# A change to a kernel

A Trainium2 kernel in Tile. Each change is traced through the code before it is run; then its result is given, and at the end why.

## The inputs

The reference program's inputs, by name, type and shape:

~~~text
x: float32 [1, 384, 192, 192]
L0_conv_w_qkv: float32 [1152, 384]
L0_conv_b_qkv: float32 [1152]
L0_conv_w_dw: float32 [1152, 1, 3, 3]
L0_conv_b_dw: float32 [1152]
L0_conv_w_proj: float32 [384, 384]
L0_conv_b_proj: float32 [384]
L0_conv_temperature: float32 [8, 1, 1]
L0_conv_a1: float32 [1]
L0_conv_a2: float32 [1]
L0_conv_a3: float32 [1]
L0_conv_a4: float32 [1]
L1_conv_w0: float32 [384, 1, 13, 13]
L1_conv_w1: float32 [384, 1, 5, 5]
L1_conv_w2: float32 [384, 1, 7, 7]
L1_conv_w3: float32 [384, 1, 5, 5]
L1_conv_w4: float32 [384, 1, 3, 3]
L1_conv_w5: float32 [384, 1, 3, 3]
L1_conv_w6: float32 [384, 1, 3, 3]
L1_conv_bn0: float32 [4, 384]
L1_conv_bn1: float32 [4, 384]
L1_conv_bn2: float32 [4, 384]
L1_conv_bn3: float32 [4, 384]
L1_conv_bn4: float32 [4, 384]
L1_conv_bn5: float32 [4, 384]
L1_conv_bn6: float32 [4, 384]
~~~

## The kernel

This version passes the check below. Parts that the changes do not touch are left out, as marked.

~~~python
from contextlib import ExitStack
import concourse.bass as bass
import concourse.tile as tile
from concourse import mybir
from concourse._compat import with_exitstack
F32 = mybir.dt.float32
AF = mybir.ActivationFunctionType
ALU = mybir.AluOpType
AX = mybir.AxisListType
PSUM = bass.MemoryType.PSUM
DRAM = bass.MemoryType.DRAM
P = 128
C = 384
NJ = C // P
H = W = 192
HW = H * W
HS = WS = 96
NG = 32
HEADS = 8
CH = C // HEADS
NPR = HEADS // 2
P2 = 2 * CH
KEEP = (CH // 2, CH * 2 // 3, CH * 3 // 4, CH * 4 // 5)
BRANCHES = ((5, 1), (7, 1), (5, 2), (3, 3), (3, 4), (3, 5))
K0 = 13
PAD = K0 // 2
NS = 112
UQ = 4
MR = H // UQ
BR, BC = 8, 16
NT, NBQ = H // BR, W // BC
NQ = MR + 3
NGR = 5
CC = 8
NE = 4
ME = MR // NE
TE = NT // NE
WP = W + 16
ZS = 24 * BC
NL = P2 // NJ
PLACES = [
# ... lines 42 to 46 left out
def tile_attn_then_large_kernel_conv(ctx: ExitStack, tc: tile.TileContext, a: dict, out: bass.AP):
    nc = tc.nc
    x = a["x"]
    const = ctx.enter_context(tc.tile_pool(name="const", bufs=1))
    dram = ctx.enter_context(tc.tile_pool(name="dram", bufs=1, space=DRAM))
    sums = dram.tile([C, HS * WS], F32, name="sums")
    pds = [dram.tile([2, P, HS // 2 * WS], F32, name=f"pd{j}") for j in range(NJ)]
    zds = [dram.tile([P, UQ * 32, ZS], F32, name=f"zd{j}") for j in range(NJ)]
    KX = BC - 1 + K0 + 32 - K0
    wfd = dram.tile([C, KX * K0], F32, name="wfd")
    ident = const.tile([P, P], F32, name="ident")
    GY = 2 * P // (C // NG)
    NY = (GY + 1) * (C // NG) - 2 * P
    gm = const.tile([P, NJ, NG], F32, name="gm")
    gmt = const.tile([NG, C + P], F32, name="gmt")
    shift = const.tile([P, NJ], F32, name="shift")
    def rsqrt(pool, v, eps, name):
        shape = list(v.shape)
        ve = pool.tile(shape, F32, name=f"{name}_ve")
        nc.vector.tensor_scalar(ve, v, eps, None, ALU.add)
        r = pool.tile(shape, F32, name=f"{name}_r")
        nc.scalar.activation(r, ve, AF.Sqrt)
        yield
        nc.vector.reciprocal(r, r)
        t = pool.tile(shape, F32, name=f"{name}_t")
        nc.vector.tensor_mul(t, r, r)
        nc.vector.tensor_mul(t, t, ve)
        nc.vector.tensor_scalar(t, t, -0.5, 1.5, ALU.mult, ALU.add)
        nc.vector.tensor_mul(r, r, t)
        return r
    def group_stats(pool, psum, mv, name, gw, terms, outs, apart=False):
        ks = [k for k, _ in terms]
        own = slice(ks[0], ks[-1] + 1)
        nk = mv.shape[1]
        def mean_of(r):
            ps = psum.tile([NG, 1], F32, tag="gs", name=f"{name}_ps")
            for k in ks:
                nc.tensor.matmul(ps, lhsT=gw[:, k, :], rhs=r[:, k, 0:1], start=(k == ks[0]), stop=(k == ks[-1]))
            return ps
        ps = mean_of(mv)
        mean = pool.tile([NG, 1], F32, name=f"{name}_mean")
        yield
        nc.vector.tensor_copy(mean, ps)
        yield
        pb = psum.tile([P, nk, 1], F32, tag="gs", name=f"{name}_pb")
        for k, j in terms:
            nc.tensor.matmul(pb[:, k], lhsT=gmt[:, j * P : (j + 1) * P], rhs=mean, start=True, stop=True)
        s = pool.tile([P, nk, 1], F32, name=f"{name}_s")
        if apart:
            yield
        nc.vector.tensor_sub(s[:, own], mv[:, own, 0:1], pb[:, own])
        nc.vector.tensor_mul(s[:, own], s[:, own], s[:, own])
        nc.vector.tensor_add(s[:, own], s[:, own], mv[:, own, 1:2])
        yield
        if not apart:
            yield
        pv = mean_of(s)
        var = pool.tile([NG, 1], F32, name=f"{name}_var")
        if apart:
            yield
        nc.vector.tensor_copy(var, pv)
        r = yield from rsqrt(pool, var, 1e-5, name)
        sb = pool.tile([NG, 2], F32, name=f"{name}_sb")
        nc.vector.tensor_copy(sb[:, 0:1], r)
        nc.vector.scalar_tensor_tensor(sb[:, 1:2], mean, -1.0, r, ALU.mult, ALU.mult)
        yield
        if not apart:
            yield
        pc = psum.tile([P, NJ, 2], F32, tag="gs", name=f"{name}_pc")
        for j in outs:
            nc.tensor.matmul(pc[:, j], lhsT=gmt[:, j * P : (j + 1) * P], rhs=sb, start=True, stop=True)
        return pc
    def in_one(gen):
        while True:
            try:
                next(gen)
            except StopIteration as e:
                return e.value
    R = 4
    NB = HS // R
    SR = 2
    ctx_x = ExitStack()
    ax = ctx_x.enter_context(tc.tile_pool(name="ax", bufs=4, side="right"))
    xts = {}
    def load(B, sb):
        row0 = (B % NB * R + sb * SR) * 2
        xt = ax.tile([P, NJ, 2 * SR * W], F32, tag="xt", name=f"xt_{B}_{sb}")
        nc.sync.dma_start(
            out=xt,
            in_=x[:, row0 * W : (row0 + 2 * SR) * W].rearrange("(j p) n -> p j n", p=P),
        )
        xts[B, sb] = xt
    gn0 = const.tile([P, NJ, 2], F32, name="gn0")
    mv0 = const.tile([P, NJ, 2], F32, name="mv0")
    mvx = const.tile([P, 6, 2], F32, name="mvx")
    BY_ACT = (4, 7, 10, 13, 16, 19)
    PART = len(BY_ACT) * R / HS
    PARTS = (1 - PART, PART)
    terms = [(0, 0), (1, 0), (2, NJ), (3, 1), (4, 1), (5, 2)]
    ctx_v, ctx_a, ctx_qk = ExitStack(), ExitStack(), ExitStack()
    vpool = ctx_v.enter_context(tc.tile_pool(name="vpool", bufs=1))
    v = vpool.tile([P, NJ, HS, WS], F32, name="v")
    ssq = vpool.tile([P, 2 * NJ, NB], F32, name="ssq")
    bd = vpool.tile([P, NPR, P], F32, name="bd")
    aq = ctx_a.enter_context(tc.tile_pool(name="aq", bufs=1))
    NM = 3 * NJ
    nqk = 2 * NJ
    bq = aq.tile([P, NM], F32, name="bq")
    wd = aq.tile([P, NM, 9], F32, name="wd")
    bdw = aq.tile([P, NM], F32, name="bdw")
    wqk = aq.tile([P, NJ, 2 * C], F32, name="wqk")
    wqkv = a["wqkvT"].rearrange("(j p) o -> p j o", p=P)
    gps = ctx_a.enter_context(tc.tile_pool(name="gram", bufs=1, space=PSUM))
    gram = gps.tile([2 * CH, NPR, 2 * CH], F32, name="gram")
    qkvps = ctx_a.enter_context(tc.tile_pool(name="qkvps", bufs=2, space=PSUM))
    free = v.rearrange("p j h w -> p (j h w)")
    ZQ = 32 * NJ // NB
    FB = R * 2 * W
    HB = FB // 2
    NKEEP = 2
    EARLY = [(B, m) for B in range(6) for m in range(NJ)]
    LATE = 2
    o = 3 * ZQ * K0 * BC + 7 * BC
    kept = {}
    for j in range(2):
        for b in range(EARLY[-1][0] + 1 - NKEEP):
            kept[j, b] = free[:, o : o + FB]
            o += FB
    halves = [t[:, HB:] for t in kept.values()]
    begun = {}
    o_spare = o
    for key in EARLY:
        if halves and key[0] >= NKEEP:
            begun[key] = halves.pop()
        else:
            begun[key] = free[:, o : o + HB]
            o += HB
    spare = free[:, o_spare : o_spare + HW * NY // P]
    assert o >= o_spare + HW * NY // P
    assert (NJ * HS * WS - o) % FB >= 2 * SR * WS
    ring = [free[:, o + n * FB : o + (n + 1) * FB] for n in range((NJ * HS * WS - o) // FB)]
    def halved(t):
        return t.rearrange("p (r w) -> p r w", r=SR)
    filled = []
    def fill(B, m, sb):
        if sb == 0 and (B, m) in begun:
            ps = qkvps.tile([P, SR, 512], F32, tag="qkv", name="qkv")
            nc.scalar.copy(ps[:, :, : 2 * W], halved(begun[B, m]))
            filled.append(ps)
    summed = set()
    def in_first(B, sb, j):
        return j < 2 if B < NKEEP else sb * NJ + j < 4
    def sum_up(t, xs, B, sb, j):
        xv = xs.rearrange("p (r y w x) -> p r y w x", r=SR, y=2, x=2)
        nc.gpsimd.tensor_add(t, xv[:, :, 0, :, 0], xv[:, :, 0, :, 1])
        nc.gpsimd.tensor_add(t, t, xv[:, :, 1, :, 0])
        nc.gpsimd.tensor_add(t, t, xv[:, :, 1, :, 1])
        o = (B % NB * R + sb * SR) * WS
        nc.gpsimd.dma_start(
            out=sums[j * P : (j + 1) * P, o : o + SR * WS], in_=t.rearrange("p r w -> p (r w)")
        )
        summed.add((B, sb, j))
    ctx_m = ExitStack()
    ctx_m.enter_context(tc.manual_schedule())
    with (
        tc.tile_pool(name="s1", bufs=1) as s1,
        tc.tile_pool(name="sx", bufs=1) as sx,
        tc.tile_pool(name="s_ps", bufs=2, space=PSUM) as s_ps,
    ):
        bn = s1.tile([P, NJ, 4, 7], F32, name="bn")
# ... lines 217 to 219 left out
        for B in range(2):
            for sb in range(2):
                load(B, sb)
        FX = NKEEP * FB
        NX = (HW - FX) // FB
        NS0 = 2 * 2 * 2
        ring += [sx.tile([P, FB], F32, name=f"xs{n}") for n in range(5)]
        stats = s1.tile([P, NJ, NS0 + NX * (FB // 512), 6], F32, name="stats")
        wf = s1.tile([P, NJ, KX, K0], F32, name="wf")
        nc.gpsimd.memset(wf, 0.0)
        wbs = []
        for i, (k, _) in enumerate(((K0, 1),) + BRANCHES):
            wb = s1.tile([P, NJ, k, k], F32, name=f"wb{i}")
# ... lines 233 to 235 left out
            wbs.append(wb)
        xss, waiting = {}, list(range(NJ * NX))
        def load_blocks():
            while waiting:
                n = waiting[0]
                j, b = divmod(n, NX)
                if (j, b) in kept:
                    xs = kept[j, b]
                elif ring:
                    xs = ring.pop(0)
                else:
                    return
                eng = nc.scalar if n < 8 else nc.gpsimd if n % 2 == 1 else nc.sync
                eng.dma_start(out=xs, in_=x[j * P : (j + 1) * P, FX + b * FB : FX + (b + 1) * FB])
                xss[waiting.pop(0)] = xs
                if len(xss) == 2:
                    yield
        loading = load_blocks()
        next(loading)
        scale = in_one(rsqrt(s1, bn[:, :, 3, :], 1e-5, "bn"))
        nc.vector.tensor_mul(scale, scale, bn[:, :, 0, :])
        sh = s1.tile([P, NJ, 7], F32, name="sh")
        nc.vector.tensor_mul(sh, bn[:, :, 2, :], scale)
        nc.vector.tensor_sub(sh, bn[:, :, 1, :], sh)
        nc.vector.tensor_reduce(shift, sh, AX.X, ALU.add)
        assert next(loading, loading) is loading
        nc.gpsimd.dma_start(out=gm, in_=a["gm"].rearrange("(j p) g -> p j g", p=P))
        nc.gpsimd.dma_start(out=gmt[:, :C], in_=a["gmt"])
        nc.gpsimd.dma_start(out=ident, in_=a["ident"])
        nc.gpsimd.dma_start(out=bq[:, :nqk], in_=a["b_qkv"][:, :nqk])
# ... lines 266 to 269 left out
        gw = s1.tile([P, len(terms), NG], F32, name="gw")
        def merge():
            c0 = BC - 1
            for j in range(NJ):
                nc.gpsimd.tensor_scalar(wf[:, j, c0 : c0 + K0, :], wbs[0][:, j], scale[:, j, 0:1], None, ALU.mult)
                yield
                for i, (k, r) in enumerate(BRANCHES):
                    o = PAD - r * (k - 1) // 2
                    n = r * (k - 1) + 1
                    zv = wf[:, j, c0 + o : c0 + o + n : r, o : o + n : r]
                    wb = wbs[i + 1][:, j]
                    nc.gpsimd.tensor_scalar(wb, wb, scale[:, j, i + 1 : i + 2], None, ALU.mult)
                    nc.gpsimd.tensor_add(zv, zv, wb)
                    yield
            nc.gpsimd.memset(gw[:, 2], 0.0)
            nc.gpsimd.memset(gw[:, 2, GY : GY + 1], NY / P / (C // NG))
            nc.gpsimd.tensor_copy(gw[:, 5], gm[:, 2])
            yield
            for j in range(2):
                for q, part in enumerate(PARTS):
                    nc.gpsimd.tensor_scalar(gw[:, 3 * j + q], gm[:, j], part, None, ALU.mult)
            yield
            nc.gpsimd.tensor_copy(gmt[:, C:], gmt[:, 2 * P - 1 : 2 * P].to_broadcast([NG, P]))
        merging = merge()
        def rows_stats(n):
            xt = xts[n // 2, n % 2]
            for j in range(NJ):
                nc.vector.bn_stats(stats[:, j, 2 * n, :], xt[:, j, :512])
                nc.vector.bn_stats(stats[:, j, 2 * n + 1, :], xt[:, j, 512:])
        def early():
            pc = yield from group_stats(s1, s_ps, mvx, "ge", gw, terms[:5], (0, 1), True)
            yield
            nc.vector.tensor_copy(gn0[:, :2], pc[:, :2])
            half, todo = {}, early_sums
            for B in range(EARLY[-1][0] + 1):
                half[B] = [xts[B, 0][:, j] if B < NKEEP else kept[j, B - NKEEP][:, :HB] for j in range(2)]
            def ready(B):
                for j in range(2):
                    if B in half:
                        t = half[B][j]
                        nc.scalar.activation(t, t, AF.Identity, bias=gn0[:, j, 1:2], scale=gn0[:, j, 0:1])
                        todo.append((t, B, 0, j))
            ready(0)
            for n, (B, m) in enumerate(EARLY):
                if m == 0:
                    ready(B + 1)
                ps = qkvps.tile([P, SR, 512], F32, tag="qkv", name="qkv")
                for r in range(SR):
                    for j in range(2):
                        nc.tensor.matmul(
                            ps[:, r, : 2 * W],
                            lhsT=wqk[:, j, m * P : (m + 1) * P],
                            rhs=half[B][j][:, r * 2 * W : (r + 1) * 2 * W],
                            start=(j == 0),
                            stop=(j == 1),
                        )
                if n == len(EARLY) - 1:
                    yield True
                nc.scalar.copy(halved(begun[B, m]), ps[:, :, : 2 * W])
                if n < 2 * NKEEP:
                    normalize(n // 2, 1, n % 2)
                    todo.append((xts[n // 2, 1][:, n % 2], n // 2, 1, n % 2))
                if n >= len(EARLY) - LATE - 1:
                    yield True
        def normalize(B, sb, j):
            xt = xts[B, sb]
            nc.scalar.activation(xt[:, j], xt[:, j], AF.Identity, bias=gn0[:, j, 1:2], scale=gn0[:, j, 0:1])
        early_sums = []
        first = early()
        going = False
        pivot = s1.tile([P, 2, 2], F32, name="pivot")
        acc = s1.tile([P, 2, len(BY_ACT), 2], F32, name="acc")
        done = [NS0] * NJ
        for n in range(NJ * NX):
            if n in (1, 3, 5, 7):
                rows_stats(n // 2)
            j, b = divmod(n, NX)
            xt = xss.pop(n)
            if j < 2 and b in BY_ACT:
                sums2 = acc[:, j, BY_ACT.index(b)]
                nc.scalar.activation(xt, xt, AF.Identity, bias=pivot[:, j, 0:1], accum_out=sums2[:, 0:1])
                nc.scalar.activation(xt, xt, AF.Square, accum_out=sums2[:, 1:2])
            else:
                for q in range(FB // 512):
                    nc.vector.bn_stats(stats[:, j, done[j], :], xt[:, q * 512 : (q + 1) * 512])
                    done[j] += 1
                    if j == 2 and not going:
                        going = next(first)
                if j < 2 and b == 0:
                    nc.vector.bn_aggr(pivot[:, j], stats[:, j, NS0 : done[j]].rearrange("p n s -> p (n s)"))
                    nc.vector.tensor_scalar(pivot[:, j, 0:1], pivot[:, j, 0:1], -1.0, None, ALU.mult)
            if (j, b) not in kept:
                ring.append(xt)
            for _ in load_blocks():
                pass
            next(merging, None)
            if n == NX - 4:
                for jj in range(2):
                    nc.scalar.dma_start(out=wqk[:, jj, :C], in_=wqkv[:, jj, :C])
                y0 = 2 * P
                nc.scalar.dma_start(
                    out=spare, in_=x[y0 : y0 + NY, :].rearrange("c (k n) -> (c k) n", k=P // NY)
                )
            if n == NX + 15:
                w = HW * NY // P // 6
                sy = s1.tile([P, 6, 6], F32, name="sy")
                for q in range(6):
                    nc.vector.bn_stats(sy[:, q, :], spare[:, q * w : (q + 1) * w])
                nc.vector.bn_aggr(mvx[:, 2, :], sy.rearrange("p n s -> p (n s)"))
            if b == NX - 1:
                nc.vector.bn_aggr(
                    mvx[:, (0, 3, 5)[j], :], stats[:, j, : done[j]].rearrange("p n s -> p (n s)")
                )
                if j < 2:
                    m = mvx[:, 3 * j + 1, :]
                    nc.vector.tensor_reduce(m, acc[:, j].rearrange("p n s -> p s n"), AX.X, ALU.add)
                    nc.vector.tensor_scalar(m, m, 1.0 / len(BY_ACT) / FB, None, ALU.mult)
                    t = s1.tile([P, 1], F32, name=f"sq{j}")
                    nc.vector.tensor_mul(t, m[:, 0:1], m[:, 0:1])
                    nc.vector.tensor_sub(m[:, 1:2], m[:, 1:2], t)
                    nc.vector.tensor_sub(m[:, 0:1], m[:, 0:1], pivot[:, j, 0:1])
        for n, (t, B, sb, j) in enumerate(early_sums):
            o = NJ * HS * WS - (n % 2 + 1) * SR * WS
            sum_up(free[:, o : o + SR * WS].rearrange("p (r w) -> p r w", r=SR), t, B, sb, j)
        nc.sync.dma_start(out=wqk[:, 2, :C], in_=wqkv[:, 2, :C])
        nc.sync.dma_start(out=wqk[:, :, C:], in_=wqkv[:, :, C : 2 * C])
        nc.sync.dma_start(
            out=wfd.rearrange("(j p) s -> p j s", p=P), in_=wf.rearrange("p j x y -> p j (x y)")
        )
        last = group_stats(s1, s_ps, mvx, "g0", gw, terms[3:], (2,))
        for _ in range(5):
            next(last)
        next(first)
        pc = in_one(last)
        nc.vector.tensor_copy(gn0[:, 2:], pc[:, 2:])
        normalize(0, 0, 2)
        next(first)
        fill(0, 0, 0)
        normalize(0, 1, 2)
        next(first)
        assert next(first, first) is first
    mv1 = const.tile([P, NJ, 2], F32, name="mv1")
    pre = const.tile([P, NJ, 2], F32, name="pre")
    bpj = const.tile([P, NJ], F32, name="bpj")
    quarter = const.tile([P, NJ], F32, name="quarter")
    ctx_l1 = ExitStack()
    with ctx_v:
        NEG = -(2.0**127)
        a2 = ctx_a.enter_context(tc.tile_pool(name="a2", bufs=1))
        aw = ctx_a.enter_context(tc.tile_pool(name="aw", bufs=1))
        a1 = ctx_qk.enter_context(tc.tile_pool(name="a1", bufs=1))
        trps = ctx_qk.enter_context(tc.tile_pool(name="trps", bufs=2, space=PSUM))
        jps = ctx_qk.enter_context(tc.tile_pool(name="jps", bufs=1, space=PSUM))
        wv = a2.tile([P, NJ, C], F32, name="wv")
        def load_v(c):
            m = nqk + c
            for q, n, ch in PLACES[c]:
                nc.sync.dma_start(out=wv[:, :, c * P + q : c * P + q + n], in_=wqkv[:, :, 2 * C + ch : 2 * C + ch + n])
                mm, p = divmod(2 * C + ch, P)
                nc.sync.dma_start(out=bq[q : q + n, m : m + 1], in_=a["b_qkv"][p : p + n, mm : mm + 1])
                nc.sync.dma_start(out=bdw[q : q + n, m : m + 1], in_=a["b_dw"][p : p + n, mm : mm + 1])
                nc.sync.dma_start(out=wd[q : q + n, m, :], in_=a["w_dw"][2 * C + ch : 2 * C + ch + n, :])
        gap = free[:, 3 * ZQ * K0 * BC : 3 * ZQ * K0 * BC + 7 * BC]
        nc.gpsimd.memset(gap, 0.0)
        def clear(n):
            j, n = divmod(n, 2 * UQ)
            u, below = divmod(n, 2)
            o, k = ((4 + u + K0) * BC, 7 - u) if below else (0, 4 + u)
            zd = zds[j]
            nc.gpsimd.dma_start(
                out=bass.AP(
                    zd.tensor, zd.offset + u * 32 * ZS + o, [[UQ * 32 * ZS, P], [ZS, 32], [1, k * BC]]
                ),
                in_=gap[:, : k * BC].unsqueeze(1).to_broadcast([P, 32, k * BC]),
            )
        pool_t = []
        for m in range(NM):
            pt = (a1 if m < 2 * NJ else a2).tile([P, R + 2, WS + 2], F32, name=f"pooled{m}")
            nc.gpsimd.memset(pt, 0.0)
            pool_t.append(pt)
        def rows(b):
            k0 = 1 if b == 0 else 0
            return k0, R - k0, R - k0 + (1 if b == NB - 1 else 0)
        accs = {}
        def normalize(B, sb, j):
            if B < NKEEP and j < 2 or B == 0:
                return
            xt = xts[B, sb]
            nc.scalar.activation(xt[:, j], xt[:, j], AF.Identity, bias=gn0[:, j, 1:2], scale=gn0[:, j, 0:1])
        def add_up(B, sb, j):
            if in_first(B % NB, sb, j) == (B < NB) and (B, sb, j) not in summed:
                t = aw.tile([P, SR, WS], F32, tag="sum", name="sum", bufs=2)
                sum_up(t, xts[B, sb][:, j], B, sb, j)
        def project(B, m, sb):
            js = range(NJ)
            if filled:
                ps, js = filled.pop(), (NJ - 1,)
            else:
                ps = qkvps.tile([P, SR, 512], F32, tag="qkv", name="qkv")
# ... lines 469 to 481 left out
        def pool(m, sb, ps):
            mx = aw.tile([P, SR, WS], F32, tag="mx", name="mx", bufs=2)
            nc.vector.tensor_reduce(
                mx,
                ps[:, :, : 2 * W].rearrange("p r (y w x) -> p r w y x", y=2, x=2),
                AX.XY,
                ALU.max,
            )
            k = 2 + sb * SR
            nc.scalar.activation(
                pool_t[m][:, k : k + SR, 1 : 1 + WS], mx, AF.Identity, bias=bq[:, m : m + 1]
            )
        def begin(b, m):
# ... lines 495 to 498 left out
            else:
                acc = a1.tile([P, R + 1, WS], F32, name=f"acc_{b}_{m}", tag="acc", bufs=8)
# ... lines 501 to 507 left out
            )
        def taps(b, m, half):
            k0, n, na = rows(b)
            acc = accs[b, m]
# ... lines 512 to 522 left out
        def end(b, m):
            if m < 2 * NJ:
                na = rows(b)[2]
                junk = jps.tile([P, R + 1, WS], F32, name=f"junk_{b}_{m}", tag="junk")
                nc.scalar.activation(
                    junk[:, :na], accs[b, m][:, :na], AF.Square, accum_out=ssq[:, m, b : b + 1]
                )
            if b < NB - 1:
                pt = pool_t[m]
                nc.scalar.copy(pt[:, 0:2, 1 : 1 + WS], pt[:, R : R + 2, 1 : 1 + WS])
        def turn(b, i):
            n = min(P, rows(b)[2] * WS - i * P)
            qk = []
            for s in range(2):
                ps = trps.tile([P, C], F32, tag="tr", name="tr")
                for j in range(NJ):
                    acc = accs[b, s * NJ + j].rearrange("p r w -> p (r w)")
                    nc.tensor.transpose(ps[:n, j * P : (j + 1) * P], acc[:, i * P : i * P + n], ident)
                t = a1.tile([P, C], F32, tag=f"qk{s}", name=f"qk{s}")
                nc.scalar.copy(t[:n], ps[:n])
                qk.append(t)
            return qk, n, (b, i) == (0, 0), (b, i) == (NB - 1, chunks(NB - 1) - 1)
        def chunks(b):
            return -(-rows(b)[2] * WS // P)
        def add_gram(qk, n, first, last):
            for pr in range(NPR):
                cols = slice(pr * 2 * CH, (pr + 1) * 2 * CH)
                nc.tensor.matmul(
                    gram[:, pr, :],
                    lhsT=qk[0][:n, cols],
                    rhs=qk[1][:n, cols],
                    start=(first and pr == 0),
                    stop=(last and pr == NPR - 1),
                    skip_group_check=True,
                )
# ... lines 558 to 583 left out
        def attend(c1, c_ps):
            half = c1.tile([P2, 2], F32, name="half")
            nc.sync.dma_start(out=half, in_=a["half"])
            shid = c1.tile([P, 3 * P], F32, name="shid")
            nc.sync.dma_start(out=shid, in_=a["shid"])
            temp = c1.tile([P2, NPR], F32, name="temp")
# ... lines 590 to 595 left out
            gain = c1.tile([P2, len(KEEP)], F32, name="gain")
# ... lines 597 to 599 left out
            wide = c1.tile([P2, NPR, P], F32, name="wide")
            nc.gpsimd.memset(wide, 0.0)
            nc.gpsimd.memset(bd, 0.0)
            some = [c1.tile([P2, NPR, 8], F32, name=f"some{n}") for n in range(2)]
# ... lines 604 to 606 left out
            ss = c1.tile([P, 2 * NJ], F32, name="ss")
# ... lines 608 to 610 left out
            rn = c1.tile([P, 2 * NJ], F32, name="rn")
# ... lines 612 to 614 left out
            t = c1.tile([P, 2 * NJ], F32, name="rnt")
# ... lines 616 to 621 left out
            rb = c1.tile([P, NJ, P2], F32, name="rb")
# ... lines 623 to 625 left out
            rkp = c_ps.tile([P2, C], F32, name="rkp", tag="att")
            for j in range(NJ):
                nc.tensor.matmul(rkp[:, j * P : (j + 1) * P], lhsT=rb[:, j], rhs=ident, start=True, stop=True)
            rqp = c_ps.tile([P2, NPR], F32, name="rqp", tag="att")
# ... lines 630 to 640 left out
            rk = c1.tile([P2, NPR, P2], F32, name="rk")
            nc.scalar.copy(rk.rearrange("p a b -> p (a b)"), rkp)
            yield
            rqt = c1.tile([P2, NPR], F32, name="rqt")
            nc.vector.tensor_copy(rqt, rqp)
            gs = c1.tile([P2, NPR, P2], F32, name="gs")
            nc.vector.tensor_mul(gs, gram, rk)
            yield
            s = c1.tile([P2, NPR, CH], F32, name="s")
# ... lines 650 to 656 left out
            mx = c1.tile([P2, NPR], F32, name="mxs")
            nc.vector.tensor_reduce(mx, s, AX.X, ALU.max)
            e = c1.tile([P2, NPR, CH], F32, name="e")
# ... lines 660 to 662 left out
            at = c1.tile([P2, NPR, CH], F32, name="at")
            def soft(i, left):
                me = c1.tile([P2, NPR, CH], F32, name=f"me{i}")
                nc.vector.scalar_tensor_tensor(me, left, NEG, e, ALU.is_equal, ALU.mult)
                zs = c1.tile([P2, NPR], F32, name=f"zs{i}")
# ... lines 668 to 679 left out
            top = c1.tile([P2, NPR, 8], F32, name="top")
            for i, kk in enumerate(KEEP):
                while taken < kk:
                    n = min(8, kk - taken)
                    rest = c1.tile([P2, NPR, CH], F32, name=f"left{i}_{taken}")
# ... lines 685 to 694 left out
            def places(pr):
                if pr == NJ:
                    return [(0, P2, 0)]
                return [(q, n, ch - pr * P2) for q, n, ch in PLACES[pr][:-1]]
# ... lines 699 to 712 left out
            for pr in range(NPR):
                bp = c_ps.tile([P, P2], F32, name=f"bdp{pr}", tag="att")
# ... lines 715 to 721 left out
        def at(step, f, *args):
            late.setdefault(step, []).append((f, args))
        turned = []
        def turn_next(b, i):
            turned.append(turn(b, i))
        def gram_next():
            add_gram(*turned.pop(0))
        attention = []
        def begin_attention():
            ctx_qk.close()
            c1 = ctx_qk.enter_context(tc.tile_pool(name="c1", bufs=1))
            c_ps = ctx_qk.enter_context(tc.tile_pool(name="c_ps", bufs=2, space=PSUM))
            attention.append(attend(c1, c_ps))
# ... lines 735 to 789 left out
        RB = 4
        NBK = RB * WS
        NBB = HS // RB
        b2 = ctx_v.enter_context(tc.tile_pool(name="b2", bufs=1))
        wp = b2.tile([P, NJ, C], F32, name="wp")
        stats_s = b2.tile([P, NJ, NBB, 6], F32, name="stats_s")
        smj = {}
        def load_sum(n):
            i, b = divmod(n, NBB)
            smj[n] = b2.tile([P, NBK], F32, tag="smj", name=f"smj_{n}", bufs=5)
            nc.sync.dma_start(out=smj[n], in_=sums[i * P : (i + 1) * P, b * NBK : (b + 1) * NBK])
        with (
            tc.tile_pool(name="bx", bufs=3) as bx,
            tc.tile_pool(name="bg", bufs=3) as bg,
            tc.tile_pool(name="b1", bufs=1) as b1,
            tc.tile_pool(name="b1_ps", bufs=2, space=PSUM) as b1_ps,
        ):
            nc.sync.dma_start(out=bpj, in_=a["b_proj"])
            def load_sums(b):
                sm = bx.tile([P, NJ - 1, NBK], F32, tag="sm", name=f"sm_{b}")
                nc.sync.dma_start(
                    out=sm, in_=sums[P:, b * NBK : (b + 1) * NBK].rearrange("(j p) n -> p j n", p=P)
                )
                return sm
            def sum_stats(b):
                sm = sms.pop(0)
                for j in range(1, NJ):
                    nc.vector.bn_stats(stats_s[:, j, b, :], sm[:, j - 1])
            heads = [slice(NL * c, NL * c + NL) for c in range(NJ)]
            def of_block(c, b):
                return v[:, c, b * RB : (b + 1) * RB, :].rearrange("p r w -> p (r w)")
            def gather(b):
                hx = b1.tile([P2, NBK], F32, tag="hx", name=f"hx_{b}", bufs=3)
                for c, p in enumerate(heads):
                    nc.gpsimd.tensor_copy(hx[p], of_block(c, b)[p])
                return hx
            with tc.manual_schedule():
                t = b1.tile([P, NJ], F32, name="t")
                nc.vector.reciprocal(t, gn0[:, :, 0])
                nc.vector.tensor_scalar(quarter, t, 0.25, None, ALU.mult)
                nc.vector.tensor_mul(t, t, gn0[:, :, 1])
                nc.vector.tensor_sub(pre[:, :, 0], bpj, t)
                nc.vector.memset(mv1, 1.0)
                d = b1.tile([P, 2, 1], F32, name="d")
                nc.vector.tensor_sub(d, mvx[:, 0:4:3, 0:1], mvx[:, 1:5:3, 0:1])
                nc.vector.tensor_mul(d, d, d)
                nc.vector.tensor_scalar(d, d, PART * (1 - PART), None, ALU.mult)
                for q, part in enumerate(PARTS):
                    nc.vector.scalar_tensor_tensor(d, mvx[:, q : q + 4 : 3, 1:2], part, d, ALU.mult, ALU.add)
                nc.vector.tensor_copy(mv0[:, :2, 1:2], d)
                nc.vector.tensor_copy(mv0[:, 2, 1:2], mvx[:, 5, 1:2])
                hxs = [gather(b) for b in range(2)]
# ... lines 842 to 845 left out
                for b in range(NBB):
                    if b + 2 < NBB:
                        hxs.append(gather(b + 2))
                    if b >= 2:
                        sum_stats(b - 2)
                        sms.append(load_sums(b))
                    pss = []
                    for c in range(NPR):
                        k = P if c < NJ else P2
                        ps = b1_ps.tile([P, NBK], F32, tag=f"av{c}", name="av")
                        nc.tensor.matmul(
                            ps[:k],
                            lhsT=bd[:k, c, :k],
# ... lines 859 to 865 left out
                    g = bg.tile([P2, NBK], F32, tag="gx", name=f"gx_{b}")
# ... lines 867 to 876 left out
        NK = C // CC
        KK = P // CC
        l1 = ctx_l1.enter_context(tc.tile_pool(name="l1", bufs=1, side="right"))
        l1a = ctx_l1.enter_context(tc.tile_pool(name="l1a", bufs=1, side="right"))
        d1 = ctx_l1.enter_context(tc.tile_pool(name="d1", bufs=1, side="right"))
        d_ps = ctx_l1.enter_context(tc.tile_pool(name="d_ps", bufs=1, space=PSUM))
        l_ps = ctx_l1.enter_context(tc.tile_pool(name="l_ps", bufs=4, space=PSUM))
        par = l1.tile([P, KK, NJ, 2], F32, name="par")
        edge = l1.tile([P, 2, KK, NJ, 2], F32, name="edge")
        cb = l1.tile([P, C], F32, name="cb")
        xn, xp = [], []
        def patches(pool, i):
            t = pool.tile([P, ME + 1, WP], F32, name=f"xn{i}")
            nc.gpsimd.memset(t[:, :, :PAD], 0.0)
            nc.gpsimd.memset(t[:, :, PAD + W :], 0.0)
            xn.append(t)
            t = pool.tile([P, CC, NQ, NBQ], F32, name=f"xp{i}")
            xp.append(t)
        def xn_of(k):
            return xn[max(0, k - 1) % 2]
        patches(l1, 0)
        mask = l1.tile([P, UQ, BC], F32, name="mask")
        nc.vector.tensor_copy(mask, ident.rearrange("p (u c) -> p u c", u=UQ)[:, :, PAD : PAD + BC])
        sdb = l1.tile([P, C], F32, name="sdb")
        inside = d1.tile([P, 2], F32, name="inside")
# ... lines 902 to 906 left out
        of = d1.tile([P, KK], F32, name="of")
        nc.vector.tensor_reduce(of, idv, AX.X, ALU.add)
        nth = d1.tile([P, CC], F32, name="nth")
        nc.vector.tensor_reduce(nth, ident.rearrange("p (k c) -> p c k", c=CC), AX.X, ALU.add)
        spread = d1.tile([P, UQ, CC, NE], F32, name="spread")
# ... lines 912 to 914 left out
        def derive(i, stats):
            mvs = d1.tile([P, 2], F32, name="mvs", tag="mvs")
            nc.vector.bn_aggr(mvs, stats_s[:, i].rearrange("p n s -> p (n s)"))
            t = d1.tile([P, 1], F32, name="t", tag="t")
            nc.vector.tensor_mul(t, mvs[:, 1:2], quarter[:, i : i + 1])
            nc.vector.tensor_mul(t, t, quarter[:, i : i + 1])
            nc.vector.tensor_sub(pre[:, i, 1:2], mv0[:, i, 1:2], t)
            mvt = d1.tile([P, 2], F32, name="mvt", tag="mvt")
            nc.vector.bn_aggr(mvt, stats[:, i].rearrange("p n s -> p (n s)"))
            nc.vector.tensor_add(mv1[:, i], mvt, pre[:, i])
            yield
            yield
# ... lines 927 to 930 left out
            pc = yield from group_stats(
                d1, d_ps, mv1, f"g1_{i}", gm, [(j, j) for j in range(i + 1)], range(i + 1)
            )
            chp = d1.tile([P, nj, 2], F32, name="chp", tag="chp")
            nc.vector.tensor_copy(chp, pc[:, own])
            sd = d1.tile([P, nj], F32, name="sd", tag="sd")
            nc.vector.reciprocal(sd, chp[:, :, 0])
            mean = d1.tile([P, nj], F32, name="mean", tag="mean")
# ... lines 939 to 941 left out
            dd = d1.tile([P, KK, nj * 2], F32, name="dd", tag="dd")
            nc.vector.tensor_mul(
                dd,
                of.unsqueeze(2).to_broadcast([P, KK, nj * 2]),
                chp.rearrange("p j s -> p (j s)").unsqueeze(1).to_broadcast([P, KK, nj * 2]),
            )
            sv = d1.tile([P, 2, nj, P], F32, name="sv", tag="sv")
            for q, t in enumerate((mean, sd)):
                nc.vector.tensor_copy(sv[:, q], t.unsqueeze(2).to_broadcast([P, nj, P]))
            yield
            yield
            pp = d_ps.tile([P, KK, nj * 2], F32, tag="gs", name=f"pp{i}")
# ... lines 954 to 961 left out
            ps = d_ps.tile([P, 2, nj, P], F32, tag="gs", name=f"shp{i}")
# ... lines 963 to 977 left out
        def rotate(kind, k, turn, shape, n):
            pool, bufs = (l1a, 1) if turn % n == 0 else (pools["more"], n - 1)
            return pool.tile(shape, F32, tag=kind, name=f"{kind}_{k}", bufs=bufs)
# ... lines 981 to 1015 left out
        def load_taps(k, eng=nc.sync, n=CC):
            wt = taps[k] = rotate("wt", k, k, [P, CC, ZS], 3)
            j, kk = divmod(k, KK)
            for c in range(0, CC, n):
                c0 = kk * CC + c
                eng.dma_start(out=wt[:, c : c + n], in_=zds[j][c0 : c0 + n].rearrange("c p z -> p c z"))
                yield
        def patch(k, lo=0, hi=CC):
            for c in range(lo, hi):
                cc = k * CC + c
                w = taps[k][:, c, 10 * BC : 14 * BC]
                nc.vector.scalar_tensor_tensor(
                    w, mask.rearrange("p u x -> p (u x)"), sdb[:, cc : cc + 1], w, ALU.mult, ALU.add
                )
        def residual(k, eng=nc.gpsimd, n=ME + 1):
            for m0 in range(0, ME + 1, n):
                m1 = min(m0 + n, ME + 1)
                rv = raws[k][:, m0:m1].rearrange("p m (w x) -> p (m w) x", x=2)
                uv = ups[k][:, m0:m1].rearrange("p m w -> p (m w)")
                eng.tensor_add(rv, rv, uv.unsqueeze(2).to_broadcast([P, (m1 - m0) * WS, 2]))
                yield
        def normalize1(k, i):
            j, kk = divmod(k, KK)
            raw, t = raws[k], xn_of(k)
            m0, m1, pr = ((1, ME, par), (0, 1, edge[:, 0]), (ME, ME + 1, edge[:, 1]))[i]
            nc.scalar.activation(
                t[:, m0:m1, PAD : PAD + W],
                raw[:, m0:m1],
                AF.Identity,
                bias=pr[:, kk, j, 1:2],
                scale=pr[:, kk, j, 0:1],
            )
# ... lines 1048 to 1061 left out
        def convolve(k, c, co):
            wt, d = taps[k], xp[k % 2]
            ps = l_ps.tile([P, NT, NBQ], F32, tag="conv", name="conv")
# ... lines 1065 to 1076 left out
        def finish(k, co, lo, n=TE, engines=(nc.gpsimd,)):
            o = lo.tile([P, TE, 2, W], F32, tag="o", name=f"o_{k}")
# ... lines 1079 to 1097 left out
        def all_of(gen):
            for _ in gen:
                pass
        running = []
        def advance():
            for g in list(running):
                if next(g, running) is running:
                    running.remove(g)
        with (
            tc.tile_pool(name="by", bufs=3) as by,
            tc.tile_pool(name="b2_ps", bufs=3, space=PSUM) as b2_ps,
        ):
            stats1 = l1.tile([P, NJ, NBB, 6], F32, name="stats_t")
            with tc.manual_schedule():
                for n in range(NJ * NBB):
# ... lines 1113 to 1118 left out
                    ps = b2_ps.tile([P, NBK], F32, tag="pj", name="pj")
# ... lines 1120 to 1127 left out
                    pj = by.tile([P, 2, RB // 2, WS], F32, tag="pjs", name="pjs", bufs=6)
# ... lines 1129 to 1134 left out
                    t = by.tile([P, NBK], F32, tag="cell", name="cell", bufs=1)
# ... lines 1136 to 1177 left out
    with (
        tc.tile_pool(name="l2", bufs=1) as l2,
        tc.tile_pool(name="more", bufs=1) as more,
        tc.tile_pool(name="lo", bufs=2) as lo,
    ):
        pools["more"] = more
        with tc.manual_schedule():
# ... lines 1185 to 1188 left out
            for k in range(NK):
# ... lines 1190 to 1194 left out
                co = lo.tile([P, CC, NT, NBQ], F32, tag="co", name=f"co_{k}")
# ... lines 1196 to 1214 left out
def kernel(**inputs):
# ... lines 1216 to 1218 left out
    def get(name):
        return np.asarray(inputs[name])
# ... lines 1221 to 1248 left out
    for name, v in arrays.items():
        aps[name] = nc.dram_tensor(f"in_{name}", v.shape, mybir.dt.from_np(v.dtype), kind="ExternalInput").ap()
    out = nc.dram_tensor("out_0", (C, H, W), F32, kind="ExternalOutput").ap()
# ... lines 1252 to 1256 left out
~~~

## The check

Each version is built for the chip and then run in the instruction-level simulator with its race detector on. The run must end, and the outputs must be finite and agree with the reference within bounds. A version can fail by a data race, a semaphore race, a deadlock, NaN or inf, wrong values, a read of memory that it has not written, or a refusal by the build. The simulator fills memory that was never written with NaN and refuses most reads of bytes that still belong to an earlier tile. Tile gives a tile its slot at its first write; tiles of one tag take their slots in the order in which the code first writes them, while other ready work may be reordered; a deadlock over slots is found when the kernel is built.

## Change 1, to the kernel above

~~~diff
--- before.py
+++ after.py
@@ -55,10 +55,10 @@
     KX = BC - 1 + K0 + 32 - K0
     wfd = dram.tile([C, KX * K0], F32, name="wfd")
     ident = const.tile([P, P], F32, name="ident")
-    GY = 2 * P // (C // NG)
-    NY = (GY + 1) * (C // NG) - 2 * P
+    CG = C // NG
+    MORE = [-P * (j + 1) % CG for j in range(2)]
     gm = const.tile([P, NJ, NG], F32, name="gm")
-    gmt = const.tile([NG, C + P], F32, name="gmt")
+    gmt = const.tile([NG, C + 2 * P], F32, name="gmt")
     shift = const.tile([P, NJ], F32, name="shift")
     def rsqrt(pool, v, eps, name):
         shape = list(v.shape)
@@ -81,7 +81,7 @@
         def mean_of(r):
             ps = psum.tile([NG, 1], F32, tag="gs", name=f"{name}_ps")
             for k in ks:
-                nc.tensor.matmul(ps, lhsT=gw[:, k, :], rhs=r[:, k, 0:1], start=(k == ks[0]), stop=(k == ks[-1]))
+                nc.tensor.matmul(ps, lhsT=gw[k], rhs=r[:, k, 0:1], start=(k == ks[0]), stop=(k == ks[-1]))
             return ps
         ps = mean_of(mv)
         mean = pool.tile([NG, 1], F32, name=f"{name}_mean")
@@ -138,11 +138,11 @@
         xts[B, sb] = xt
     gn0 = const.tile([P, NJ, 2], F32, name="gn0")
     mv0 = const.tile([P, NJ, 2], F32, name="mv0")
-    mvx = const.tile([P, 6, 2], F32, name="mvx")
+    mvx = const.tile([P, 7, 2], F32, name="mvx")
     BY_ACT = (4, 7, 10, 13, 16, 19)
     PART = len(BY_ACT) * R / HS
     PARTS = (1 - PART, PART)
-    terms = [(0, 0), (1, 0), (2, NJ), (3, 1), (4, 1), (5, 2)]
+    terms = [(0, NJ), (1, 0), (2, 0), (3, NJ + 1), (4, 1), (5, 1), (6, 2)]
     ctx_v, ctx_a, ctx_qk = ExitStack(), ExitStack(), ExitStack()
     vpool = ctx_v.enter_context(tc.tile_pool(name="vpool", bufs=1))
     v = vpool.tile([P, NJ, HS, WS], F32, name="v")
@@ -181,8 +181,11 @@
         else:
             begun[key] = free[:, o : o + HB]
             o += HB
-    spare = free[:, o_spare : o_spare + HW * NY // P]
-    assert o >= o_spare + HW * NY // P
+    spares = []
+    for n in MORE:
+        spares.append(free[:, o_spare : o_spare + HW * n // P])
+        o_spare += HW * n // P
+    assert sum(MORE) * HW // P <= NKEEP * NJ * HB
     assert (NJ * HS * WS - o) % FB >= 2 * SR * WS
     ring = [free[:, o + n * FB : o + (n + 1) * FB] for n in range((NJ * HS * WS - o) // FB)]
     def halved(t):
@@ -267,7 +270,12 @@
             out=wd[:, :nqk], in_=a["w_dw"][: nqk * P].rearrange("(m p) t -> p m t", p=P)
         )
         nc.gpsimd.dma_start(out=bdw[:, :nqk], in_=a["b_dw"][:, :nqk])
-        gw = s1.tile([P, len(terms), NG], F32, name="gw")
+        gwt = s1.tile([P, 2 * NJ - 2, NG], F32, name="gw")
+        gw = []
+        for j in range(2):
+            e = stats[:, j].rearrange("p n s -> p (n s)")
+            gw += [e[:, -3 * NG : -2 * NG], gwt[:, 2 * j], gwt[:, 2 * j + 1]]
+        gw.append(gm[:, 2])
         def merge():
             c0 = BC - 1
             for j in range(NJ):
@@ -281,61 +289,95 @@
                     nc.gpsimd.tensor_scalar(wb, wb, scale[:, j, i + 1 : i + 2], None, ALU.mult)
                     nc.gpsimd.tensor_add(zv, zv, wb)
                     yield
-            nc.gpsimd.memset(gw[:, 2], 0.0)
-            nc.gpsimd.memset(gw[:, 2, GY : GY + 1], NY / P / (C // NG))
-            nc.gpsimd.tensor_copy(gw[:, 5], gm[:, 2])
-            yield
             for j in range(2):
+                g = P * (j + 1) // CG
+                nc.gpsimd.memset(gw[3 * j], 0.0)
+                nc.gpsimd.memset(gw[3 * j][:, g : g + 1], MORE[j] / P / CG)
                 for q, part in enumerate(PARTS):
-                    nc.gpsimd.tensor_scalar(gw[:, 3 * j + q], gm[:, j], part, None, ALU.mult)
-            yield
-            nc.gpsimd.tensor_copy(gmt[:, C:], gmt[:, 2 * P - 1 : 2 * P].to_broadcast([NG, P]))
+                    nc.gpsimd.tensor_scalar(gw[3 * j + 1 + q], gm[:, j], part, None, ALU.mult)
+                yield
+                k = P * (j + 1) - 1
+                nc.gpsimd.tensor_copy(
+                    gmt[:, C + j * P : C + (j + 1) * P], gmt[:, k : k + 1].to_broadcast([NG, P])
+                )
+                yield
         merging = merge()
+        def sum_one():
+            if early_sums:
+                t, B, sb, j = early_sums.pop(0)
+                o = NJ * HS * WS - (len(early_sums) % 2 + 1) * SR * WS
+                sum_up(free[:, o : o + SR * WS].rearrange("p (r w) -> p r w", r=SR), t, B, sb, j)
         def rows_stats(n):
             xt = xts[n // 2, n % 2]
             for j in range(NJ):
                 nc.vector.bn_stats(stats[:, j, 2 * n, :], xt[:, j, :512])
                 nc.vector.bn_stats(stats[:, j, 2 * n + 1, :], xt[:, j, 512:])
+        def ready(B, sb, j):
+            t = xts[B, sb][:, j] if B < NKEEP else kept[j, B - NKEEP][:, :HB]
+            nc.scalar.activation(t, t, AF.Identity, bias=gn0[:, j, 1:2], scale=gn0[:, j, 0:1])
+            early_sums.append((t, B, sb, j))
+            pieces[B, sb, j] = t
+        def multiply(B, m, js, ps=None):
+            start = ps is None
+            if start:
+                ps = qkvps.tile([P, SR, 512], F32, tag="qkv", name="qkv")
+            for r in range(SR):
+                for j in js:
+                    nc.tensor.matmul(
+                        ps[:, r, : 2 * W],
+                        lhsT=wqk[:, j, m * P : (m + 1) * P],
+                        rhs=pieces[B, 0, j][:, r * 2 * W : (r + 1) * 2 * W],
+                        start=(start and j == js[0]),
+                        stop=(j == js[-1]),
+                        skip_group_check=not start,
+                    )
+            return ps
+        def put_by(B, m, ps):
+            nc.scalar.copy(halved(begun[B, m]), ps[:, :, : 2 * W])
+        def first_chunk():
+            pc = yield from group_stats(s1, s_ps, mvx, "ga", gw, terms[:3], (0,), True)
+            yield
+            nc.vector.tensor_copy(gn0[:, 0], pc[:, 0])
+            yield
+            blocks = sorted({B for B, _ in EARLY if B >= NKEEP})
+            ready(blocks[0], 0, 0)
+            for B, m in EARLY:
+                if B < NKEEP:
+                    continue
+                ps = multiply(B, m, (0,))
+                if m == 0 and B + 1 in blocks:
+                    ready(B + 1, 0, 0)
+                if m > 0 and B - NKEEP < 2 * NKEEP // (NJ - 1) and m < NJ:
+                    n = (B - NKEEP) * (NJ - 1) + m - 1
+                    ready(n // 2, n % 2, 0)
+                put_by(B, m, ps)
+                yield
+                yield
         def early():
-            pc = yield from group_stats(s1, s_ps, mvx, "ge", gw, terms[:5], (0, 1), True)
-            yield
-            nc.vector.tensor_copy(gn0[:, :2], pc[:, :2])
-            half, todo = {}, early_sums
-            for B in range(EARLY[-1][0] + 1):
-                half[B] = [xts[B, 0][:, j] if B < NKEEP else kept[j, B - NKEEP][:, :HB] for j in range(2)]
-            def ready(B):
-                for j in range(2):
-                    if B in half:
-                        t = half[B][j]
-                        nc.scalar.activation(t, t, AF.Identity, bias=gn0[:, j, 1:2], scale=gn0[:, j, 0:1])
-                        todo.append((t, B, 0, j))
-            ready(0)
+            pc = yield from group_stats(s1, s_ps, mvx, "ge", gw, terms[1:6], (1,), True)
+            yield
+            nc.vector.tensor_copy(gn0[:, 1], pc[:, 1])
+            ready(0, 0, 1)
+            ahead = None
             for n, (B, m) in enumerate(EARLY):
-                if m == 0:
-                    ready(B + 1)
-                ps = qkvps.tile([P, SR, 512], F32, tag="qkv", name="qkv")
-                for r in range(SR):
-                    for j in range(2):
-                        nc.tensor.matmul(
-                            ps[:, r, : 2 * W],
-                            lhsT=wqk[:, j, m * P : (m + 1) * P],
-                            rhs=half[B][j][:, r * 2 * W : (r + 1) * 2 * W],
-                            start=(j == 0),
-                            stop=(j == 1),
-                        )
+                if m == 0 and B < EARLY[-1][0]:
+                    ready(B + 1, 0, 1)
+                ps = multiply(B, m, (0, 1)) if B < NKEEP else multiply(B, m, (1,), ahead)
+                if n + 1 < len(EARLY) and EARLY[n + 1][0] >= NKEEP:
+                    fill(*EARLY[n + 1], 0)
+                    ahead = filled.pop()
                 if n == len(EARLY) - 1:
                     yield True
-                nc.scalar.copy(halved(begun[B, m]), ps[:, :, : 2 * W])
-                if n < 2 * NKEEP:
-                    normalize(n // 2, 1, n % 2)
-                    todo.append((xts[n // 2, 1][:, n % 2], n // 2, 1, n % 2))
+                put_by(B, m, ps)
+                if n < NKEEP:
+                    ready(n, 1, 1)
                 if n >= len(EARLY) - LATE - 1:
                     yield True
         def normalize(B, sb, j):
             xt = xts[B, sb]
             nc.scalar.activation(xt[:, j], xt[:, j], AF.Identity, bias=gn0[:, j, 1:2], scale=gn0[:, j, 0:1])
-        early_sums = []
-        first = early()
+        early_sums, pieces = [], {}
+        begin, first = first_chunk(), early()
         going = False
         pivot = s1.tile([P, 2, 2], F32, name="pivot")
         acc = s1.tile([P, 2, len(BY_ACT), 2], F32, name="acc")
@@ -353,6 +395,8 @@
                 for q in range(FB // 512):
                     nc.vector.bn_stats(stats[:, j, done[j], :], xt[:, q * 512 : (q + 1) * 512])
                     done[j] += 1
+                    if j == 1:
+                        next(begin, None)
                     if j == 2 and not going:
                         going = next(first)
                 if j < 2 and b == 0:
@@ -363,40 +407,38 @@
             for _ in load_blocks():
                 pass
             next(merging, None)
-            if n == NX - 4:
-                for jj in range(2):
-                    nc.scalar.dma_start(out=wqk[:, jj, :C], in_=wqkv[:, jj, :C])
-                y0 = 2 * P
+            if n % 2 == 1:
+                sum_one()
+            if j < 2 and b == NX - 16:
+                w = P * (j + 1)
                 nc.scalar.dma_start(
-                    out=spare, in_=x[y0 : y0 + NY, :].rearrange("c (k n) -> (c k) n", k=P // NY)
-                )
-            if n == NX + 15:
-                w = HW * NY // P // 6
-                sy = s1.tile([P, 6, 6], F32, name="sy")
-                for q in range(6):
-                    nc.vector.bn_stats(sy[:, q, :], spare[:, q * w : (q + 1) * w])
-                nc.vector.bn_aggr(mvx[:, 2, :], sy.rearrange("p n s -> p (n s)"))
+                    out=spares[j], in_=x[w : w + MORE[j], :].rearrange("c (k n) -> (c k) n", k=P // MORE[j])
+                )
+                nc.scalar.dma_start(out=wqk[:, j, :C], in_=wqkv[:, j, :C])
+            if j < 2 and b == NX - 6:
+                k = HW * MORE[j] // P // 384
+                sy = stats[:, j, -k:]
+                for q in range(k):
+                    nc.vector.bn_stats(sy[:, q, :], spares[j][:, q * 384 : (q + 1) * 384])
+                nc.vector.bn_aggr(mvx[:, 3 * j, :], sy.rearrange("p n s -> p (n s)"))
             if b == NX - 1:
                 nc.vector.bn_aggr(
-                    mvx[:, (0, 3, 5)[j], :], stats[:, j, : done[j]].rearrange("p n s -> p (n s)")
+                    mvx[:, (1, 4, 6)[j], :], stats[:, j, : done[j]].rearrange("p n s -> p (n s)")
                 )
                 if j < 2:
-                    m = mvx[:, 3 * j + 1, :]
+                    m = mvx[:, 3 * j + 2, :]
                     nc.vector.tensor_reduce(m, acc[:, j].rearrange("p n s -> p s n"), AX.X, ALU.add)
                     nc.vector.tensor_scalar(m, m, 1.0 / len(BY_ACT) / FB, None, ALU.mult)
                     t = s1.tile([P, 1], F32, name=f"sq{j}")
                     nc.vector.tensor_mul(t, m[:, 0:1], m[:, 0:1])
                     nc.vector.tensor_sub(m[:, 1:2], m[:, 1:2], t)
                     nc.vector.tensor_sub(m[:, 0:1], m[:, 0:1], pivot[:, j, 0:1])
-        for n, (t, B, sb, j) in enumerate(early_sums):
-            o = NJ * HS * WS - (n % 2 + 1) * SR * WS
-            sum_up(free[:, o : o + SR * WS].rearrange("p (r w) -> p r w", r=SR), t, B, sb, j)
         nc.sync.dma_start(out=wqk[:, 2, :C], in_=wqkv[:, 2, :C])
         nc.sync.dma_start(out=wqk[:, :, C:], in_=wqkv[:, :, C : 2 * C])
         nc.sync.dma_start(
             out=wfd.rearrange("(j p) s -> p j s", p=P), in_=wf.rearrange("p j x y -> p j (x y)")
         )
-        last = group_stats(s1, s_ps, mvx, "g0", gw, terms[3:], (2,))
+        last = group_stats(s1, s_ps, mvx, "g0", gw, terms[4:], (2,))
         for _ in range(5):
             next(last)
         next(first)
@@ -447,6 +489,8 @@
             pt = (a1 if m < 2 * NJ else a2).tile([P, R + 2, WS + 2], F32, name=f"pooled{m}")
             nc.gpsimd.memset(pt, 0.0)
             pool_t.append(pt)
+        while early_sums:
+            sum_one()
         def rows(b):
             k0 = 1 if b == 0 else 0
             return k0, R - k0, R - k0 + (1 if b == NB - 1 else 0)
@@ -831,13 +875,13 @@
                 nc.vector.tensor_sub(pre[:, :, 0], bpj, t)
                 nc.vector.memset(mv1, 1.0)
                 d = b1.tile([P, 2, 1], F32, name="d")
-                nc.vector.tensor_sub(d, mvx[:, 0:4:3, 0:1], mvx[:, 1:5:3, 0:1])
+                nc.vector.tensor_sub(d, mvx[:, 1:5:3, 0:1], mvx[:, 2:6:3, 0:1])
                 nc.vector.tensor_mul(d, d, d)
                 nc.vector.tensor_scalar(d, d, PART * (1 - PART), None, ALU.mult)
                 for q, part in enumerate(PARTS):
-                    nc.vector.scalar_tensor_tensor(d, mvx[:, q : q + 4 : 3, 1:2], part, d, ALU.mult, ALU.add)
+                    nc.vector.scalar_tensor_tensor(d, mvx[:, q + 1 : q + 5 : 3, 1:2], part, d, ALU.mult, ALU.add)
                 nc.vector.tensor_copy(mv0[:, :2, 1:2], d)
-                nc.vector.tensor_copy(mv0[:, 2, 1:2], mvx[:, 5, 1:2])
+                nc.vector.tensor_copy(mv0[:, 2, 1:2], mvx[:, 6, 1:2])
                 hxs = [gather(b) for b in range(2)]
                 sms = [load_sums(b) for b in range(2)]
                 for c in range(NJ):
@@ -929,7 +973,7 @@
             nj = i + 1 - j0
             own = slice(j0, i + 1)
             pc = yield from group_stats(
-                d1, d_ps, mv1, f"g1_{i}", gm, [(j, j) for j in range(i + 1)], range(i + 1)
+                d1, d_ps, mv1, f"g1_{i}", [gm[:, j] for j in range(NJ)], [(j, j) for j in range(i + 1)], range(i + 1)
             )
             chp = d1.tile([P, nj, 2], F32, name="chp", tag="chp")
             nc.vector.tensor_copy(chp, pc[:, own])
~~~

### Trace

1. The hunks, in order.
 - Constants: `CG = 12`, `MORE = [4, 8]` (-128 mod 12, -256 mod 12); `gmt` grows by 128 columns (512 B).
 - `mean_of` indexes a list, `gw[k]`.
 - `mvx` has 7 rows, `terms` 7 entries.
 - `spares` replaces `spare` in `free`.
 - `gw` becomes views of `stats`, `gwt` and `gm`; `merge()` fills those of `stats` and `gwt`, and `gmt[:, C:]`.
 - New `sum_one`, `ready`, `multiply`, `put_by` and `first_chunk`; `early` is rebuilt on them.
 - The main loop advances `begin` after each `bn_stats` of j = 1, calls `sum_one`, and moves the DMAs.
 - Leftover sums are drained after the pools are made; the `mvx` indices shift; `derive` passes a list.

2. Sizes. FB = 4·2·192 = 1536, HB = 768, NX = (36864 − 3072)/1536 = 22, NS0 = 8. `stats` has 8 + 66 = 74 entries per j, or 444 columns. For j < 2, 16 blocks use `bn_stats`, so `done` ends at 8 + 48 = 56, column 336. The view `e[:, -96:-64]` is columns 348 to 379. `sy` has k = 3 (entries 71 to 73) for j = 0 and k = 6 (68 to 73, from column 408) for j = 1. Nothing overlaps, and j = 2 has its own row of `stats`.

3. Spares. Widths are 36864·4/128 = 1152 and 2304, 3456 in all, against 6·768 = 4608. Those bytes are `begun` of blocks 0 and 1, written only by `early`, which starts at j = 2. The spares are loaded at b = 6 and read at b = 16 of their own j, before that. The rearrange factors are k = 32 and 16, giving rows of 1152 and 2304. This closes.

4. Indices of `mvx`. Rows are 0 and 3 for the extra channels, 1 and 4 for DVE, 2 and 5 for ACT, 6 for j = 2. The slices `1:5:3` and `2:6:3` give (1,4) and (2,5); `q + 1 : q + 5 : 3` gives the same pairs. `terms[4:]` for chunk 2 holds k = 4, 5, 6. These agree.

5. Are the inputs of `first_chunk` ready when it reads them? `BRANCHES` has six entries, so `merge()` yields 1 + 6 = 7 times per j, 21 times in all. `next(merging, None)` stands at the end of each trip, so call 1 is at n = 0, call 2 at n = 1 and call 21 at n = 20. Call 22, at the end of n = 21, writes `gw[0]`, `gw[1]` and `gw[2]` and yields. Call 23, at the end of n = 22, runs the copy into `gmt[:, C : C + P]`.

6. The consumer: n = 22 is j = 1, b = 0, and this block is not in `BY_ACT`. It has three `bn_stats`, each followed by `next(begin, None)`.
 - q = 0, call 1: `mean_of(mvx)` reads `gw[0..2]`, written at n = 21, and `mvx[:, 0:3]`, also written by then. Good.
 - q = 1, call 2: `nc.vector.tensor_copy(mean, ps)`.
 - q = 2, call 3: the `pb` matmuls. The first term is (0, NJ), so its operand is `lhsT=gmt[:, j * P : (j + 1) * P]` with j = 3, columns 384 to 511.
 All three calls precede this trip's `next(merging, None)`.

7. Does anything else write columns 384 to 511 earlier? The only printed writers of `gmt` are the DMA into `gmt[:, :C]`, which ends at column 383, and the copy in `merge()`. Lines 217 to 219 and 233 to 235 are left out; their neighbours handle `bn` and `wb`, and nothing there is assumed. The block is under `tc.manual_schedule()`, so each engine keeps the code order of its own instructions. Dependency tracking makes a read wait for writes traced before it, while the copy is traced after the matmul and could only be held back behind it. `const` is the first SBUF pool, so these bytes never held another tile. The matmul therefore reads fill NaN.

8. Does the NaN spread? Matmul k = 0 writes `pb[:, 0]`, which is NaN on every output partition, since each sums over 32 rows of unwritten weights. `tensor_sub` over `own` = 0:3 takes it into `s[:, 0]`, and the matmul in `mean_of(s)` carries it into `var`. Then `rsqrt`, `sb`, `pc` and `gn0[:, 0]` are NaN, and `ready` spreads that over chunk 0 of x. The passing code did not meet this order, because its group statistics began only at j = 2 (n = 44), long after `merge()` had ended.

9. When does `first_chunk` first write `begun`? The yields in `group_stats` with `apart` number seven, counting the one in `rsqrt`; the yields after `pc` and after the `gn0` copy make nine. Blocks b = 0, 1, 2 give nine calls, so call 10 falls at b = 3 after q = 0. It runs `put_by(2, 0, ps)`. `kept` is built in the order (0,0) to (1,3), and `halves.pop()` gives `begun[2, 0]` the second half of `kept[1, 3]`, elements 768 to 1535. The `bn_stats` with q = 1 (512 to 1023) and q = 2 (1024 to 1535) of that same block come afterwards and read projection results in place of x. That is a second fault: 768 of 36864 samples per channel of chunk 1 are wrong, deterministically.

10. The other `begun` halves: (2,1) is `kept[1, 2]` at call 12, whose statistics were read at b = 2. Later pops lie in `kept[1, 1]`, `kept[1, 0]` and `kept[0, *]`, all already consumed. Only the first is early.

11. `multiply` continuing a filled tile: `fill` puts the half product into PSUM by ScalarE, and the matmul for j = 1 uses start False. The Trainium skill (PSUM page) says engine writes do not set the written bits, so an add needs bits left by earlier matmuls. The two slots of tag `qkv` have each been written over the same columns by the `(0, 1)` groups of blocks 0 and 1, six tiles over two slots. Each bank's last start cleared its bits and then set columns 0 to 383. The matmul therefore adds, and this closes.

12. Scratch for the sums: two alternating areas of 192 columns at the end of `free`, outside the ring by the `(…) % FB >= 2 * SR * WS` assertion. `len(early_sums) % 2` alternates with steady pops, and a repeat would only serialize through tracked dependencies. `while early_sums` drains before `project` and `summed` matter. This closes.

13. Weighing. Step 6 is certain under the code order and comes first, at n = 22. Step 9 is also certain but later, at n = 25, and alone would only shift values. The unwritten columns are filled with NaN, and no earlier tile owns them, so the forecast is that the failure shows as NaN out of the `pb` matmul. Naming it a read of unwritten memory is the near alternative.

Verdict before the run: it produces NaN or inf (chance of passing: 4 in 100).

### Result

The version read memory that it had not written, or went out of bounds.

~~~text
RuntimeError: Attempt to read data for sbuf tensor gmt_70 (id: 8) accessed memory that's uninitialized
~~~

## Trying a fix

Steps 5 to 7 found this: the uninitialized bytes of `gmt_70` are columns 384 to 511, read by call 3 of `begin` at n = 22 before merge call 23 writes them. Step 9 adds the early `put_by(2, 0, ps)`. Starting `begin` one block later repairs both orders.

~~~diff
--- before.py
+++ after.py
@@ -396,5 +396,5 @@
                     nc.vector.bn_stats(stats[:, j, done[j], :], xt[:, q * 512 : (q + 1) * 512])
                     done[j] += 1
-                    if j == 1:
+                    if j == 1 and b > 0:
                         next(begin, None)
                     if j == 2 and not going:
~~~

Call 3 of `begin` moves to n = 23, after the copy at the end of n = 22. Block 4 goes to ScalarE, so call 10 falls at b = 5, after the statistics of `kept[1, 3]`. Forty-five calls remain in j = 1 and `first_chunk` needs 34, so it still ends before `early`. What could remain is a fault in the rebuilt accumulation or sums that the first failure hid; the printed orders show none. Chance of passing: 86 in 100.

The patched version passed the check.

The run confirms that the first read now follows its writer; it was not made on a chip. The patch cures both orders: call 10 falls at b = 5, after the statistics of `kept[1, 3]`. It gives up the overlap of `begin` with the three `bn_stats` of block 0. That the bytes are "columns 384 to 511" is inferred: the message names only the tensor.

## Why change 1 failed

The deciding rule is code order, with or without `tc.manual_schedule()`: a read waits only for writes traced before it, so a read traced before its only writer cannot wait for it. Before the change the group statistics began at j = 2, n = 44, after `merge()` had ended. A chip (not run) would be harmed, since the matmul would take leftover SBUF bytes into the chunk 0 statistics.

The same rule covers step 9: a read traced after an overwrite takes the new values.

The trace in hindsight. The fault was foreseen, but the predicted kind of failure was not: NaN was forecast, and the run stopped at the read. Steps 5 to 7 decided it, and their call counts hold on recounting.

False: step 7, "The matmul therefore reads fill NaN", with its conclusion in step 13, "the failure shows as NaN out of the `pb` matmul". The message shows that the read itself is refused, so no `pb` result and no spread as in step 8 is reached.

The counts of step 9 hold too. The passing run raises no objection to steps 11 and 12, but settles nothing about a chip.

To carry over. When a change moves a consumer generator earlier among interleaved generators, count the `next()` calls up to each first read and up to the write of every operand, including newly added columns that the initial DMA does not cover. Count also up to each first overwrite of a buffer that still has readers.
